# A change to a kernel

A Trainium2 kernel in raw Bass. Each change is traced through the code before it is run; then its result is given, and at the end why.

## The inputs

From the reference program:

~~~python
kernel_name = 'mk_xattn_ffn_d2_seqx_r8_9327f2'
~~~

The reference program's inputs, by name, type and shape:

~~~text
x: float32 [128, 64, 128]
ctx_1024: float32 [128, 64, 128]
L0_xattn_Wq: float32 [128, 128]
L0_xattn_bq: float32 [128]
L0_xattn_Wo: float32 [128, 128]
L0_xattn_bo: float32 [128]
L0_ffn_centroids: float32 [64, 128]
L0_ffn_expert_biases: float32 [64]
L0_ffn_Ws_up: float32 [128, 64]
L0_ffn_Ws_down: float32 [64, 128]
L0_ffn_W_up: float32 [64, 128, 64]
L0_ffn_W_down: float32 [64, 64, 128]
L1_xattn_Wq: float32 [128, 128]
L1_xattn_bq: float32 [128]
L1_xattn_Wk: float32 [128, 128]
L1_xattn_bk: float32 [128]
L1_xattn_Wv: float32 [128, 128]
L1_xattn_bv: float32 [128]
L1_xattn_Wo: float32 [128, 128]
L1_xattn_bo: float32 [128]
L1_ffn_weight: float32 [128, 128]
L1_ffn_ln_gamma: float32 [128]
L1_ffn_ln_beta: float32 [128]
~~~

## The kernel

This version passes the check below. Parts that the changes do not touch are left out, as marked.

~~~python
from contextlib import ExitStack
import numpy as np
import concourse.bass as bass
from concourse import mybir
F32 = mybir.dt.float32
F32R = mybir.dt.float32r
BF16 = mybir.dt.bfloat16
F16 = mybir.dt.float16
I32 = mybir.dt.int32
ALU = mybir.AluOpType
ACT = mybir.ActivationFunctionType
AX = mybir.AxisListType
P = 128
S = 64
D = 128
TILES = 64
H = 16
# ... lines 18 to 20 left out
PAIRS = E // 2 + 1
# ... lines 22 to 27 left out
def at_least(eng, sem, value):
    if isinstance(value, int) and value <= 0:
        return
    eng.wait_ge(sem, value)
def wait_apart(eng, sem, value, idle):
    at_least(eng, sem, value)
    if not isinstance(value, int):
        eng.sem_inc(idle, 1)
def pipeline(eng, count, lag, unroll, step, looped=None):
# ... lines 37 to 39 left out
    looped = count if looped is None else looped
    with eng.Fori(first // unroll, looped // unroll) as g:
        for r in range(unroll):
            step(g * unroll + r, r)
    for t in range(looped, count + lag):
# ... lines 45 to 53 left out
def attention(nc, cst, dram, x, ctxT, x_res, raw, held, norms, routing, sem, n_tiles=TILES):
    peeled = 16
    looped = n_tiles - 16
    pieces = looped // 4 - peeled // 4
    piece = PAIRS * P // pieces
    with ExitStack() as mem:
        def sb(name, shape, dt=F32):
            return mem.enter_context(nc.sbuf_tensor(name, shape, dt))
        def psum(name, shape, dt=F32):
            return mem.enter_context(nc.psum_tensor(name, shape, dt))
# ... lines 64 to 68 left out
        xcT = sb("xcT", [P, 4, 2, P])
# ... lines 70 to 72 left out
        prob = sb("prob", [P, 2, H, S])
# ... lines 74 to 91 left out
        pj = psum("pj", [P, 4, P])
        pt_in = pj[:, 3, :]
        pj_aff = pj[:, 0:2, :].rearrange("p a (b e) -> p (a b) e", e=E)
        ps = psum("ps", [P, 4, 512])[:, :, 0:4 * S].rearrange("p g (h k) -> p g h k", k=S)
        ppT = psum("ppT", [P, 8, P])
# ... lines 97 to 108 left out
        turned = sem("a_turned")
        turned_out = sem("a_turned_out")
        projected = sem("a_projected")
# ... lines 112 to 130 left out
        high = sem("a_high")
        idle = {e: sem(f"a_idle_{e}") for e in ("dve", "sp", "pool")}
# ... lines 133 to 146 left out
        raw_read = sem("a_raw_read")
# ... lines 148 to 151 left out
        first = [(cst["ident"][:], dram["ident"]), (cst["Wq"][:], dram["Wq"]), (cst["bqc"][:], dram["bq"].unsqueeze(1))]
# ... lines 153 to 162 left out
        with nc.Block() as block:
            @block.sync
            def _(sp):
                def step(t, r):
                    if not live(t, 0, n_tiles):
                        return
                    wait_apart(sp, projected, t - 3, idle["sp"])
                    wait_apart(sp, stats, 2 * (t - 3), idle["sp"])
                    sp.dma_start(x_res[:, bass.ds(t, 1), :], x[bass.ds(t, 1)].rearrange("a p d -> p a d")).then_inc(loaded[r], 16)
                    sp.dma_start(xcT[:, r, 1, :], ctxT[:, bass.ds(t * P, P)]).then_inc(loaded[r], 16)
# ... lines 173 to 187 left out
                def up_rows(q):
                    return (raw[:, 0, 16 * q * FH:16 * (q + 1) * FH].rearrange("p (e f) -> p e f", f=FH),
                            dram["W_up"][16 * q:16 * (q + 1)].rearrange("e d f -> d e f"))
                def down_rows(k, q):
                    return (raw[64 * k:64 * k + 64, 1, 16 * q * P:16 * (q + 1) * P].rearrange("f (j d) -> f j d", d=D),
                            dram["W_down"].rearrange("(j k) f d -> k f j d", k=2)[k][:, 16 * q:16 * (q + 1)])
                weight_loads = {
                    5: [up_rows(0)], 6: [up_rows(1)], 7: [up_rows(2)], 8: [up_rows(3)],
                    9: [down_rows(0, 0)], 10: [down_rows(1, 0)], 11: [down_rows(0, 1)], 12: [down_rows(1, 1)],
                    13: [(raw[:, 0, E // 2 * P:E // 2 * P + FH], dram["Ws_up"]), (raw[0:FH, 1, E // 2 * P:], dram["Ws_down"])],
                }
                pipeline(sp, n_tiles, peeled, 4, step, looped)
                sp.wait_ge(raw_landed, 16 * 10)
                sp.wait_ge(tables_landed, 16 * len(tables))
                routing.store(sp, 0, 0)
                sp.wait_ge(routing.stored, 16)
                for i in range(routing.SPREAD):
                    routing.spread_gates(sp, 0, i)
            @block.vector
            def _(dve):
                def stats_of(t, r):
                    at_least(dve, loaded[r], t // 4 * 32 + 32 if isinstance(t, int) else (t - r) * 8 + 32)
                    wait_apart(dve, rstd_done, 2 * (t - 1), idle["dve"])
                    nc.vector.bn_stats(st[:, r % 2, :], x_res[:, bass.ds(t, 1), :]).then_inc(stats, 1)
                def aggregate(t, r):
                    wait_apart(dve, stats, 2 * t + 1, idle["dve"])
                    nc.vector.bn_aggr(mv[:, r % 2, :], st[:, r % 2, :]).then_inc(stats, 1)
                def norm(t, r):
                    at_least(dve, rstd_done, 2 * t + 2)
                    at_least(dve, turned, t - 1)
                    nc.vector.tensor_scalar(xn[:, r % 2, :], x_res[:, bass.ds(t, 1), :], mv[:, r % 2, 0:1],
                                            rstd[:, r % 2, :], ALU.subtract, ALU.mult).then_inc(normed, 1)
                def row_max(t, r):
                    at_least(dve, scored, t + 1)
                    nc.vector.tensor_reduce(by_group(mx[:, r % 2, :]), ps, AX.X, ALU.max).then_inc(maxed, 1)
                def shift(t, r):
                    at_least(dve, maxed, t + 1)
                    at_least(dve, p_turned, 2 * (t - 1))
                    nc.vector.tensor_tensor(prob[:, r % 2].rearrange("p (g h) k -> p g h k", h=4), ps,
                                            by_group(mx[:, r % 2, :]).unsqueeze(3).to_broadcast([P, 4, 4, S]),
                                            ALU.subtract).then_inc(shifted, 1)
                def invert_sum(t, r):
                    at_least(dve, weighed, t + 1)
                    nc.vector.reciprocal(rden[:, r % 2, :], po[:, :, 8]).then_inc(recip, 1)
                def scale_out(t, r):
                    at_least(dve, recip, t + 1)
                    at_least(dve, o_turned, t - 1)
                    nc.vector.tensor_tensor(o[:, r % 2], po[:, :, 0:8], rden[:, r % 2, :].unsqueeze(2).to_broadcast([P, H, HD]),
                                            ALU.mult).then_inc(scaled, 1)
                def add_out(t, r):
                    at_least(dve, wo_done, t + 1)
                    at_least(dve, biased, t + 1)
                    nc.vector.tensor_tensor(x_res[:, bass.ds(t, 1), :], x_res[:, bass.ds(t, 1), :], po_out.unsqueeze(1),
                                            ALU.add).then_inc(added, 1)
                def route(t, r):
                    if not isinstance(t, int):
                        return
                    if t in late:
                        late[t]()
                    if t == 10:
                        at_least(dve, added, 4)
                        norms.take_stats(x_res, 0)
                    if t == 11:
                        norms.aggregate(dve, 0, idle["dve"])
                    if t == looped + 5:
                        routing.top_of(dve, 0)
                    if t == looped + 6:
                        routing.mark(dve, 0, (0, 1))
                    if t == looped + 7:
                        routing.mark(dve, 0, (2, 3))
                    if t == looped + 8:
                        routing.compare(dve, 0)
                    if looped + 9 <= t < looped + 13:
                        routing.invert(dve, 0, t - (looped + 9))
                    if t == looped + 14:
# ... lines 263 to 270 stand in the diff
                    nc.vector.tensor_reduce(wabs[:], wt_raw, AX.X, ALU.add, apply_absolute_value=True).then_inc(w_chain, 1)
                    dve.wait_ge(w_turned, 1)
                    nc.vector.tensor_copy(cst["w1T"][:], ppT[:, 4:8, :]).then_inc(w_out, 1)
                def weight_mean():
                    dve.wait_ge(w_summed, 1)
                    nc.vector.tensor_scalar(cst["beta"][:], p_beta, 1.0 / (D * D), None, ALU.mult).then_inc(w_chain, 1)
                    dve.wait_ge(w_chain, 2)
                    nc.vector.tensor_scalar(wrec[:], cst["beta"][:], 1e-5, None, ALU.add).then_inc(w_chain, 1)
                def weight_inverse():
                    dve.wait_ge(w_chain, 3)
                    nc.vector.reciprocal(wabs[:], wrec[:]).then_inc(w_chain, 1)
                def weight_round():
                    dve.wait_ge(w_chain, 4)
                    nc.vector.tensor_scalar(cst["wt"][:], wt_raw, wabs[:], 1.5 * 2 ** 23, ALU.mult, ALU.add).then_inc(w_chain, 1)
                def weight_upper():
                    dve.wait_ge(w_chain, 5)
                    nc.vector.tensor_scalar(cst["wt"][:], cst["wt"][:], 1.5 * 2 ** 23, 1.0, ALU.subtract, ALU.min).then_inc(w_chain, 1)
                def weight_lower():
                    dve.wait_ge(w_chain, 6)
                    nc.vector.tensor_scalar(cst["wt"][:], cst["wt"][:], -1.0, None, ALU.max)
                late = {4: weight_sums, 5: weight_mean, 6: weight_inverse, 7: weight_round, 8: weight_upper, 9: weight_lower}
                def step(t, r):
                    if isinstance(t, int) and t == 3:
                        dve.wait_ge(bias_made, 1)
                        nc.vector.tensor_copy(cst["boe"][:], ppT[:, 0, :])
                        nc.vector.tensor_copy(cst["centT"][:], ppT[:, 1, 0:E]).then_inc(bias_out, 1)
                    turn(t, r)
                    if isinstance(t, int) and t == 0:
                        dve.wait_ge(first_landed, 16 * len(first))
                        nc.vector.tensor_copy(bqB[:], cst["bqc"][:].to_broadcast([P, P])).then_inc(broadcast, 1)
                    if isinstance(t, int) and t == 1:
                        dve.wait_ge(second_landed, 16 * len(second))
                        nc.vector.tensor_copy(cst["maskq"][:].rearrange("p a q -> p (a q)"), mask_raw[:, 0:2 * P])
                        nc.vector.tensor_copy(cst["maskk"][:].rearrange("p h k -> p (h k)"), mask_raw[:, 2 * P:]).then_inc(masked, 1)
                    if isinstance(t, int) and t == 5:
                        dve.wait_ge(o_bias_made, 1)
                        nc.vector.tensor_copy(braw[:, 2:4, :], p_bias.unsqueeze(1).to_broadcast([3, 2, D])).then_inc(o_bias_out, 1)
                    if isinstance(t, int) and t == n_tiles + 1:
                        at_least(dve, norms.normed, 1)
                        norms.take_stats(x_res, 1)
                    if isinstance(t, int) and t == n_tiles + 2:
                        norms.aggregate(dve, 1, idle["dve"])
                nc.vector.memset(cst["ones"][:], 1.0)
                nc.vector.memset(cst["mhalf"][:], -0.5).then_inc(preset_dve, 1)
                nc.vector.memset(cst["ones3"][:], 1.0)
                nc.vector.memset(cst["bias3"][:], 0.0)
                nc.vector.memset(cst["first_rows"][:], 0.0).then_inc(spread_bv, 1)
                dve.wait_ge(spread_bv, 1)
                nc.vector.memset(cst["first_rows"][:, 0:2], 1.0)
                pipeline(dve, n_tiles, peeled, 4, step, looped)
            @block.gpsimd
            def _(pool):
                nc.gpsimd.memset(raw[:, :, E // 2 * P:], 0.0).then_inc(raw_padded, 1)
                nc.gpsimd.memset(vx[:], 0.0).then_inc(preset, 1)
                pool.wait_ge(preset, 1)
                for d in range(2):
                    nc.gpsimd.memset(vx[64 * d:64 * d + 64, :, :, :, d, 8], 1.0).then_inc(preset, 1)
                pool.wait_ge(preset, 3)
                def expand(t, k):
                    at_least(pool, qk_out, t + 1)
                    at_least(pool, scored, t - 1)
                    nc.gpsimd.tensor_tensor(kx[:, k], qkT[:, k, 1].unsqueeze(2).to_broadcast([P, 2, 4, S]),
# ... lines 333 to 342 stand in the diff
                    if isinstance(t, int) and t == 2:
                        pool.wait_ge(second_landed, 16 * len(second))
                    if isinstance(t, int) and t == 5:
                        pool.wait_ge(bias_out, 1)
                    if live(t, 3, n_tiles):
                        expand(t - 3, (r - 3) % 2)
                    if live(t, 0, n_tiles):
                        at_least(pool, stats, 2 * t + 2)
                        wait_apart(pool, normed, t - 1, idle["pool"])
                        nc.gpsimd.tensor_scalar(ve[:, r % 2, :], mv[:, r % 2, 1:2], 1e-5, None, ALU.add).then_inc(rstd_done, 1)
                        at_least(pool, rstd_done, 2 * t + 1)
                        nc.gpsimd.tensor_tensor(rstd[:, r % 2, :], ve[:, r % 2, :], cst["mhalf"][:], ALU.pow).then_inc(rstd_done, 1)
                    if live(t, 5, n_tiles):
                        at_least(pool, normed, t - 4)
                        nc.gpsimd.tensor_tensor(x_res[:, bass.ds(t - 5, 1), :], x_res[:, bass.ds(t - 5, 1), :],
                                                cst["boe"][:].unsqueeze(1), ALU.add).then_inc(biased, 1)
                    if isinstance(t, int) and t in bias_parts:
                        bias_parts[t]()
                    if isinstance(t, int) and t == 12:
                        norms.roots(pool, cst["mhalf"], 0, idle["pool"])
                    if isinstance(t, int) and t == 13:
# ... lines 364 to 371 stand in the diff
                        routing.fourth_powers(pool, nc.gpsimd, "pool", 0, (0,))
                    if isinstance(t, int) and t == looped + 6:
                        routing.fourth_powers(pool, nc.gpsimd, "pool", 0, (1,))
                    if isinstance(t, int) and t == looped + 7:
                        routing.denominator(pool, nc.gpsimd, "pool", 0)
                    if isinstance(t, int) and t == looped + 8:
                        routing.low_part(pool, 0, 0)
                    if isinstance(t, int) and t == looped + 13:
                        routing.weights(pool, nc.gpsimd, "pool", 0)
                    if isinstance(t, int) and t == looped + 15:
                        routing.gates_of(pool, nc.gpsimd, "pool", 0)
                def part(level):
                    return cst["ident"][0:3, level:level + 1]
                def bias_high():
                    pool.wait_ge(tables_landed, 16 * len(tables))
                    pool.wait_ge(o_bias_out, 1)
                    nc.gpsimd.tensor_scalar(braw[:, 0:2, :], braw[:, 0:2, :], float(S), None, ALU.mult).then_inc(parts, 1)
                    pool.wait_ge(parts, 1)
                    nc.gpsimd.tensor_copy(bpart[:], braw).then_inc(parts, 1)
                def bias_rest():
                    pool.wait_ge(parts, 2)
                    nc.gpsimd.tensor_tensor(braw, braw, bpart[:], ALU.subtract).then_inc(parts, 1)
                def bias_first():
                    nc.gpsimd.tensor_scalar(cst["bias3"][0:3], bpart[:], part(0), None, ALU.mult).then_inc(parts, 1)
                def bias_middle():
                    pool.wait_ge(parts, 4)
                    nc.gpsimd.tensor_copy(bpart[:], braw).then_inc(parts, 1)
                    pool.wait_ge(parts, 5)
                    nc.gpsimd.tensor_tensor(braw, braw, bpart[:], ALU.subtract).then_inc(parts, 1)
                def bias_add():
                    pool.wait_ge(parts, 6)
                    nc.gpsimd.tensor_scalar(bpart[:], bpart[:], part(1), None, ALU.mult).then_inc(parts, 1)
                def bias_add_on():
                    pool.wait_ge(parts, 7)
                    nc.gpsimd.tensor_tensor(cst["bias3"][0:3], cst["bias3"][0:3], bpart[:], ALU.add).then_inc(parts, 1)
                def bias_low():
                    pool.wait_ge(parts, 8)
                    nc.gpsimd.tensor_scalar(bpart[:], braw, part(2), None, ALU.mult).then_inc(parts, 1)
                def bias_low_on():
                    pool.wait_ge(parts, 9)
                    nc.gpsimd.tensor_tensor(cst["bias3"][0:3], cst["bias3"][0:3], bpart[:], ALU.add).then_inc(parts, 1)
                bias_parts = {looped: bias_high, looped + 1: bias_rest, looped + 2: bias_first, looped + 3: bias_middle,
                              looped + 9: bias_add, looped + 10: bias_add_on, looped + 11: bias_low, looped + 12: bias_low_on}
                pipeline(pool, n_tiles, peeled, 4, step, looped)
                routing.await_turned(pool, 0)
                norms.norm(pool, x_res, cst["mhalf"], 1, idle["pool"])
            @block.scalar
            def _(act):
                with nc.allow_non_contiguous_dma("biases by column, 128 words each"):
                    for dst, src in first:
                        act.dma_start(dst, src).then_inc(first_landed, 16)
                    act.wait_ge(preset_dve, 1)
                    nc.scalar.activation(warm[:], cst["mhalf"][:], ACT.Exp)
                    for dst, src in second:
                        act.dma_start(dst, src).then_inc(second_landed, 16)
                act.wait_ge(first_landed, 16 * len(first))
                def probs_out(t, r):
                    at_least(act, p_turned, 2 * t + 1)
                    at_least(act, weighed, t - 1)
                    nc.scalar.copy(pT[:, r % 2, 0:4], ppT[:, 0:4, :]).then_inc(p_out, 1)
                def probs_out_on(t, r):
                    at_least(act, p_turned, 2 * t + 2)
                    nc.scalar.copy(pT[:, r % 2, 4:8], ppT[:, 4:8, :]).then_inc(p_out, 1)
                def turned_copy(t, r):
                    at_least(act, turned, t + 1)
# ... lines 437 to 443 stand in the diff
                        routing.affinities_out(act, pj_aff, 0)
                def o_copy(t, r):
                    at_least(act, o_turned, t + 1)
                    at_least(act, wo_done, t - 1)
                    nc.scalar.copy(oT[:, r % 2], po_turned).then_inc(o_out, 1)
                def qk_copy(t, r):
                    at_least(act, projected, t + 1)
                    at_least(act, scored, t - 1)
                    nc.scalar.activation(qkT[:, r % 2].rearrange("p i b q -> p i (b q)"), pj[:, 0:2, :], ACT.Identity,
                                         bias=cst["bqc"][:]).then_inc(qk_out, 1)
                def v_copy(t, r):
                    if isinstance(t, int) and t == 0:
                        act.wait_ge(preset, 3)
                    at_least(act, weighed, t - 3)
                    for b in range(2):
                        for d in range(2):
                            ins = nc.scalar.copy(vx[64 * d:64 * d + 64, r % 4, :, b, d, 0:8],
                                                 pj[64 * b:64 * b + 64, 2, :].rearrange("p (a c d) -> p a c d", c=2, d=8)[:, :, d, :])
                    ins.then_inc(v_out, 1)
                def exponent(t, r):
                    at_least(act, shifted, t + 1)
                    nc.scalar.activation(prob[:, r % 2], prob[:, r % 2], ACT.Exp).then_inc(exped, 1)
                act.sem_inc(high, peeled)
                def high_part(t, k):
                    if isinstance(t, int):
                        return
                    if k == 0:
                        at_least(act, raw_landed, 16 * 10)
                    cols = bass.ds(((t - k) // 4 - peeled // 4) * piece + (k % 2) * (piece // 2), piece // 2)
                    nc.scalar.copy(cst[("wuh", "wdh")[k // 2]][:, cols], raw[:, k // 2, cols]).then_inc(high, 1)
                order = ((high_part, 0), (turned_copy, 2), (probs_out, 5), (o_copy, 6), (probs_out_on, 5), (exponent, 4), (qk_copy, 2),
                         (v_copy, 2))
                turn = in_order(order, n_tiles)
                def step(t, r):
                    turn(t, r)
                    if isinstance(t, int) and t == n_tiles + 2:
                        routing.gates_copy(act, pj, 0)
                    if isinstance(t, int) and t == n_tiles + 4:
                        act.wait_ge(preset_dve, 1)
                        nc.scalar.activation(warm[:], cst["mhalf"][:], ACT.Silu)
                pipeline(act, n_tiles, peeled, 4, step, looped)
            @block.tensor
            def _(pe):
                def scores(t, r):
                    at_least(pe, shifted, t)
                    at_least(pe, keys, t + 1)
                    if isinstance(t, int) and t == 0:
                        pe.wait_ge(masked, 1)
                    for half in range(2):
                        for b in range(2):
                            for g in range(4):
                                rows = slice(32 * g, 32 * g + 32)
                                nc.tensor.matmul(ps[64 * b:64 * b + 64, g, :, 32 * half:32 * half + 32],
                                                 cst["maskq"][rows, half, 64 * b:64 * b + 64], cst["maskk"][rows],
                                                 start=(half == 0), stop=False)
                    for g in range(4):
                        rows = slice(32 * g, 32 * g + 32)
                        for b in range(2):
                            ins = nc.tensor.matmul(ps[64 * b:64 * b + 64, g], qkT[rows, r % 2, 0, b], kx[rows, r % 2, b],
                                                   start=False, stop=True)
                    ins.then_inc(scored, 1)
                def turn_probs(t, r):
                    at_least(pe, exped, t + 1)
                    at_least(pe, p_out, 2 * t - 1)
                    for j in range(4):
                        ins = nc.tensor.transpose(ppT[:, j, :], prob[:, r % 2, 2 * j:2 * j + 2].rearrange("p a k -> p (a k)"),
                                                  cst["ident"][:])
                    ins.then_inc(p_turned, 1)
                def turn_probs_on(t, r):
                    at_least(pe, p_out, 2 * t)
                    for j in range(4, 8):
                        ins = nc.tensor.transpose(ppT[:, j, :], prob[:, r % 2, 2 * j:2 * j + 2].rearrange("p a k -> p (a k)"),
                                                  cst["ident"][:])
                    ins.then_inc(p_turned, 1)
                def turn_in(t, r):
                    at_least(pe, normed, t + 1)
                    at_least(pe, v_out, t)
                    if isinstance(t, int) and looped <= t < looped + 2:
                        routing.turn_pair(pj, t - looped)
                    if isinstance(t, int) and t == looped + 2:
                        routing.affinities(pe, pj_aff, 0)
                    nc.tensor.transpose(pt_in, xn[:, r % 2, :], cst["ident"][:]).then_inc(turned, 1)
                def turn_o(t, r):
# ... lines 527 to 538 stand in the diff
                    at_least(pe, added, t)
                    for j in range(8):
                        for b in range(2):
                            q = slice(64 * b, 64 * b + 64)
                            ins = nc.tensor.matmul(po[q, 2 * j:2 * j + 2, :], pT[:, r % 2, j, q], vx[:, r % 4, j, b], start=True, stop=True)
                    ins.then_inc(weighed, 1)
                def out_project(t, r):
                    at_least(pe, o_out, t + 1)
                    nc.tensor.matmul(po_out, oT[:, r % 2], cst["Wo"][:], start=True, stop=True).then_inc(wo_done, 1)
                order = ((weigh, 6), (turn_probs, 5), (turn_in, 2), (turn_probs_on, 5), (turn_o, 6), (project, 2),
                         (out_project, 6), (scores, 3))
                turn = in_order(order, n_tiles)
                def step(t, r):
                    if isinstance(t, int) and t == 0:
                        pe.wait_ge(preset_dve, 1)
                        for k in range(WARMING):
                            nc.tensor.matmul(ps[:, k % 4, 0:2].rearrange("p h k -> p (h k)"), cst["ones"][:], cst["ones"][:],
                                             start=True, stop=True)
                        pe.wait_ge(first_landed, 16 * len(first))
                    if isinstance(t, int) and t == 5:
                        pe.wait_ge(bias_out, 1)
                        pe.wait_ge(w_out, 1)
                    if isinstance(t, int) and t == 6:
                        pe.wait_ge(o_bias_out, 1)
                    turn(t, r)
                    if isinstance(t, int) and t == 2:
                        pe.wait_ge(third_landed, 16 * len(third))
                        pe.wait_ge(broadcast, 1)
                        nc.tensor.matmul(ppT[:, 0, :], bqB[:], cst["Wo"][:], start=True, stop=False)
                        nc.tensor.matmul(ppT[:, 0, :], cst["ones"][0:1, :], borow[:], start=False, stop=True)
                        nc.tensor.transpose(ppT[:, 1, 0:E], cent[:], cst["ident"][0:E, 0:E]).then_inc(bias_made, 1)
                    if isinstance(t, int) and t == 3:
                        pe.wait_ge(weights_landed, 16 * len(late_weights))
                        for k in range(4):
                            ins = nc.tensor.transpose(ppT[:, 4 + k, :], w1[:, k, :], cst["ident"][:])
                        ins.then_inc(w_turned, 1)
                    if isinstance(t, int) and t == 4:
                        pe.wait_ge(w_chain, 1)
                        nc.tensor.matmul(p_beta, cst["ones"][:], wabs[:], start=True, stop=True).then_inc(w_summed, 1)
                    if isinstance(t, int) and t == 5:
                        pe.wait_ge(w_chain, 2)
                        nc.tensor.matmul(p_bias, bv1col[:].to_broadcast([P, 3]), cst["w1T"][:, 3, :], start=True, stop=False)
                        nc.tensor.matmul(p_bias, cst["ones"][0:1, 0:3], bo1row[:], start=False, stop=True).then_inc(o_bias_made, 1)
                    if isinstance(t, int) and t == n_tiles + 2:
                        pe.wait_ge(v_out, n_tiles)
                        routing.turn_gates(pe, pj, 0)
                pipeline(pe, n_tiles, peeled, 4, step, looped)
class ChunkNorm:
    def __init__(self, nc, mem, sem):
        self.nc = nc
        sb = lambda name, shape: mem.enter_context(nc.sbuf_tensor(name, shape, F32))
        self.st = sb("r_st", [P, 4, 6])
        self.mv = sb("r_mv", [P, 4, 2])
        self.ve = sb("r_ve", [P, 4])
        self.rstd = sb("r_rstd", [P, 4])
        self.xc = sb("r_xc", [P, 4, D])
        self.xn = sb("r_xn", [P, 4, D])
        self.stats = sem("r_stats")
        self.rstd_done = sem("r_rstd")
        self.centred = sem("r_centred")
        self.normed = sem("r_normed")
    def take_stats(self, x_res, c):
        for j in range(4):
            ins = self.nc.vector.bn_stats(self.st[:, j, :], x_res[:, bass.ds(c * 4 + j, 1), :])
        ins.then_inc(self.stats, 1)
    def aggregate(self, dve, c, idle):
        wait_apart(dve, self.stats, 2 * c + 1, idle)
        for j in range(4):
            ins = self.nc.vector.bn_aggr(self.mv[:, j, :], self.st[:, j, :])
        ins.then_inc(self.stats, 1)
    def norm(self, pool, x_res, half, c, idle):
        self.roots(pool, half, c, idle)
        self.centre(x_res, c)
        self.scale(pool, c, idle)
    def roots(self, pool, half, c, idle):
# ... lines 614 to 618 left out
    def centre(self, x_res, c):
        ops = self.nc.gpsimd
        ops.tensor_tensor(self.xc[:], x_res[:, bass.ds(c * 4, 4), :], self.mv[:, :, 0:1].to_broadcast([P, 4, D]),
                          ALU.subtract).then_inc(self.centred, 1)
# ... lines 623 to 627 left out
class Routing:
    SPREAD = 4
    def __init__(self, nc, mem, sem, cst, raw, norms):
        self.nc, self.cst, self.norms = nc, cst, norms
        spare = raw.rearrange("p a c -> p (a c)")
# ... lines 633 to 665 left out
        self.turned_out = sem("r_turned_out")
# ... lines 667 to 684 left out
        self.idle = {e: sem(f"r_idle_{e}") for e in ("dve", "act", "pool", "sp", "pe")}
    def turn_in(self, pe, pt, c):
        at_least(pe, self.norms.normed, c + 1)
        at_least(pe, self.g_out, c)
        for j in range(4):
            ins = self.nc.tensor.transpose(pt[:, j, :], self.norms.xn[:, j, :], self.cst["ident"][:])
        ins.then_inc(self.turned, 1)
    def turn_pair(self, pt, k):
        for j in range(2):
            ins = self.nc.tensor.transpose(pt[:, j, :], self.norms.xn[:, 2 * k + j, :], self.cst["ident"][:])
        if k == 1:
            ins.then_inc(self.turned, 1)
    def pair_out(self, pt, k):
        self.nc.scalar.copy(self.xs[:, 2 * k:2 * k + 2, :], pt[:, 0:2, :])
        ins = self.nc.scalar.copy(self.xh[:, 0, 256 * k:256 * k + 256], pt[:, 0:2, :].rearrange("p j t -> p (j t)"))
        ins.then_inc((self.half_out, self.turned_out)[k], 1)
# ... lines 701 to 705 left out
    def high_part(self, act, pt, b):
        self.nc.scalar.copy(self.xh[:, b, :], pt[:].rearrange("p j t -> p (j t)")).then_inc(self.turned_out, 1)
    def low_part(self, pool, c, b):
        wait_apart(pool, self.turned_out, c + 1, self.idle["pool"])
        self.nc.gpsimd.tensor_tensor(self.xl[:, b, :], self.xs.rearrange("p j t -> p (j t)"), self.xh[:, b, :].bitcast(F32),
                                     ALU.subtract).then_inc(self.x_low, 1)
    def affinities(self, pe, pt_aff, c):
        at_least(pe, self.turned_out, c + 1)
# ... lines 714 to 771 left out
    def turn_gates(self, pe, pt, c):
        wait_apart(pe, self.gates, c + 1, self.idle["pe"])
        wait_apart(pe, self.aff_out, c + 1, self.idle["pe"])
        for j in range(4):
            ins = self.nc.tensor.transpose(pt[0:E, j, :], self.cw[:, j, :], self.cst["ident"][:])
# ... lines 777 to 789 left out
def experts(nc, cst, x_res, norms, routing, entry, y_mean, y_rstd, sem, chunks=TILES // 4):
# ... lines 791 to 795 left out
    with ExitStack() as mem:
        def sb(name, shape, dt=F32):
            return mem.enter_context(nc.sbuf_tensor(name, shape, dt))
        def psum(name, shape, dt=F32):
            return mem.enter_context(nc.psum_tensor(name, shape, dt))
# ... lines 801 to 808 left out
        py = psum("e_py", [P, 512])
# ... lines 810 to 824 left out
        idle = {e: sem(f"e_idle_{e}") for e in ("dve", "act", "pool", "sp", "pe")}
# ... lines 826 to 843 left out
        with nc.Block() as block:
            @block.gpsimd
            def _(pool):
# ... lines 847 to 849 left out
                def y_root(c):
                    after(y_stats, 2 * c + 2)
                    nc.gpsimd.tensor_scalar(y_ve[:], y_mv[:, :, 1:2], 1e-5, None, ALU.add).then_inc(y_eps, 1)
                    nc.gpsimd.tensor_tensor(y_mean[:, bass.ds(c * 4, 4)], y_mv[:, :, 0], cst["ones"][:, 0:4],
                                            ALU.mult).then_inc(y_rooted, 1)
                    after(y_eps, c + 1)
                    nc.gpsimd.tensor_tensor(y_rstd[:, bass.ds(c * 4, 4)], y_ve[:, :, 0], cst["mhalf"][:].to_broadcast([P, 4]),
                                            ALU.pow).then_inc(y_rooted, 1)
                def norm(c):
                    routing.await_turned(pool, c - 1)
                    norms.norm(pool, x_res, cst["mhalf"], c, idle["pool"])
                def step(n, r, chunk):
                    i = r % GROUPS
                    if live(n, 1, turns) and (r - 1) % GROUPS in low_by_pool:
# ... lines 864 to 866 left out
                        if (r - 1) % GROUPS == FULL:
                            nc.gpsimd.tensor_tensor(ml[k][:, 0, :], m[k][:, 0, :], mh[k][:, 0, :].bitcast(F32),
                                                    ALU.subtract).then_inc(m_low[1], 1)
                        else:
                            nc.gpsimd.tensor_tensor(flat(ml[k][:]), flat(m[k][:]), flat(mh[k][:]).bitcast(F32),
                                                    ALU.subtract).then_inc(m_low[1], 1)
# ... lines 873 to 875 left out
                    if exists(c + 1):
                        if i == 1:
                            routing.low_part(pool, c + 1, (r // GROUPS + 1) % 3)
# ... lines 879 to 890 left out
                    if i == 12 and exists(c + 2):
                        norm(c + 2)
# ... lines 893 to 914 left out
            def _(dve):
                def stats_of(c):
                    norms.take_stats(x_res, c)
                def aggregate(c):
                    norms.aggregate(dve, c, idle["dve"])
                def y_add(c):
                    at_least(dve, y_turned, c + 1)
                    nc.vector.tensor_tensor(x_res[:, bass.ds(c * 4, 4), :], x_res[:, bass.ds(c * 4, 4), :], pt[:],
                                            ALU.add).then_inc(y_added, 1)
                def y_stats_of(c):
                    wait_apart(dve, y_added, c + 1, idle["dve"])
                    wait_apart(dve, y_rooted, 2 * c + 2, idle["dve"])
                    for j in range(4):
                        ins = nc.vector.bn_stats(y_st[:, j, :], x_res[:, bass.ds(c * 4 + j, 1), :])
# ... lines 929 to 934 left out
                def step(n, r, chunk):
# ... lines 936 to 943 left out
                    if live(n, 1, turns) and (r - 1) % GROUPS in low_by_dve:
# ... lines 945 to 947 left out
                        nc.vector.tensor_tensor(flat(ml[k][:]), flat(m[k][:]), flat(mh[k][:]).bitcast(F32),
                                                ALU.subtract).then_inc(m_low[0], 1)
# ... lines 950 to 978 left out
                    if exists(c + 2):
                        if i == 11:
                            stats_of(c + 2)
                        if i == 12:
                            aggregate(c + 2)
# ... lines 984 to 1026 left out
            def _(pe):
                def turn_out(c):
                    at_least(pe, y_out, c + 1)
                    for j in range(4):
                        ins = nc.tensor.transpose(pt[:, j, :], yT[:, j * P:(j + 1) * P], cst["ident"][:])
                    ins.then_inc(y_turned, 1)
                def up(n, i, k, b):
                    for j in range(1 if i == FULL else 2):
                        w = slice((2 * i + j) * P, (2 * i + j) * P + P)
                        nc.tensor.matmul(pu[k][:, j, :], cst["wuh"][:, w], xh[:, b, :], start=True, stop=False)
                        nc.tensor.matmul(pu[k][:, j, :], cst["wul"][:, w], xh[:, b, :], start=False, stop=False)
                        ins = nc.tensor.matmul(pu[k][:, j, :], cst["wuh"][:, w], xl[:, b, :], start=False, stop=True)
                    ins.then_inc(up_done, 1)
                def down(n, i, k, c):
# ... lines 1041 to 1044 left out
                    for j, w in pairs:
                        nc.tensor.matmul(py[:], cst["wdh"][:, w], mh[k][:, j, :], start=(i == 0 and j == 0), stop=False)
                        nc.tensor.matmul(py[:], cst["wdl"][:, w], mh[k][:, j, :], start=False, stop=False)
                    await_low(pe, i, c)
                    for j, w in pairs:
                        ins = nc.tensor.matmul(py[:], cst["wdh"][:, w], ml[k][:, j, :], start=False, stop=(i == FULL))
# ... lines 1051 to 1076 left out
def dft_tables():
# ... lines 1078 to 1085 left out
    cols = lambda m: rows(m).T
    return {
        "dft": np.concatenate([cols(np.where(second[:, None], -sin, cos)), cols(np.where(second[:, None], cos, -sin))], 1),
# ... lines 1089 to 1091 left out
class Entry:
# ... lines 1093 to 1101 left out
    def norm_in(self, x_res, y_mean, y_rstd, n):
        for j in range(2):
            t = 2 * n + j
            ins = self.nc.vector.tensor_scalar(self.xn[:, n % 2, j], x_res[:, t, :], y_mean[:, t:t + 1], y_rstd[:, t:t + 1],
                                               ALU.subtract, ALU.mult)
        ins.then_inc(self.normed, 1)
def tail(nc, cst, entry, x_res, y_mean, y_rstd, xnT, amax, sem):
# ... lines 1109 to 1117 left out
    with ExitStack() as mem:
        def sb(name, shape, dt=F32):
            return mem.enter_context(nc.sbuf_tensor(name, shape, dt))
        def psum(name, shape):
            return mem.enter_context(nc.psum_tensor(name, shape, F32))
# ... lines 1123 to 1149 left out
        py = psum("l_py", [P, 2, D])
# ... lines 1151 to 1157 left out
        projected = sem("l_projected")
# ... lines 1159 to 1200 left out
        with nc.Block() as block:
# ... lines 1202 to 1238 left out
            def _(dve):
# ... lines 1240 to 1244 left out
                def shift(g):
                    dve.wait_ge(top, g + 1)
                    nc.vector.tensor_tensor(e[:], ext[:, :, 0:S], m8[:, :, TOP - DELAYS:TOP - DELAYS + 1].to_broadcast([P, 2, S]),
                                            ALU.subtract).then_inc(shifted, 1)
# ... lines 1249 to 1264 left out
                def invert_sum(g):
# ... lines 1266 to 1281 left out
                for s in range(STEPS):
                    g = group(s, 8)
                    if g is not None:
                        next_in(s)
                        top_of(g)
                        shift(g)
# ... lines 1288 to 1308 left out
                    if g is not None:
# ... lines 1310 to 1312 left out
                        invert_sum(g)
                        scale(g)
                    if on(s, 4):
# ... lines 1316 to 1318 left out
                        cols = slice(2 * H * (n % 4), 2 * H * (n % 4) + 2 * H)
                        nc.vector.tensor_reduce(sums[:, (n // 4) % 2, :, cols], pp[:, n % 2].rearrange("p c j (h d) -> p c (j h) d", d=HD),
# ... lines 1321 to 1344 left out
            def _(act):
                for s in range(STEPS):
# ... lines 1347 to 1351 left out
                    if on(s, 1):
                        n = s - 1
                        act.wait_ge(transformed, n + 1)
                        at_least(act, projected, 2 * (n - 1))
# ... lines 1356 to 1382 left out
                    if on(s, 2):
# ... lines 1384 to 1386 left out
                        for tiles in ((0, 1), (1, 2)) if n < APART else ((0, 2),):
                            some = slice(*tiles)
                            act.wait_ge(projected, 2 * n + tiles[1])
# ... lines 1390 to 1393 left out
            def _(pe):
                for s in range(STEPS):
# ... lines 1396 to 1403 left out
                    if g is not None:
                        pe.wait_ge(weights, g + 1)
                        at_least(pe, w_out, g)
                        nc.tensor.transpose(pw, w[:].rearrange("p b d -> p (b d)"), cst["ident"][:]).then_inc(w_turned, 1)
# ... lines 1408 to 1416 left out
                    if s == 1:
                        for j in range(4):
                            ins = nc.tensor.transpose(pd[:, j, :], entry.yT[:, j * P:(j + 1) * P], cst["ident"][:])
# ... lines 1420 to 1429 left out
                    if on(s, 13):
# ... lines 1431 to 1433 left out
                        for j in range(2):
                            ins = nc.tensor.transpose(pt[:, j, :], zn[:, n % 2, j, :], cst["ident"][:])
# ... lines 1436 to 1442 left out
                    if on(s, 2):
                        n = s - 2
                        pe.wait_ge(f_out, n + 1)
                        for j in range(2):
# ... lines 1447 to 1449 left out
                            nc.tensor.matmul(pq[:, j, 0:2, :], cst["first_rows"][:], cst["bias3"][:, 0:2, :], start=False,
                                             stop=True).then_inc(projected, 1)
# ... lines 1452 to 1462 left out
def ternary(nc, cst, x_res, xnT, amax, out, sem):
    CHUNKS = TILES // 4
    BY_DVE = (0, 1, 5, 9, 13)
    with ExitStack() as mem:
        def sb(name, shape, dt=F32):
            return mem.enter_context(nc.sbuf_tensor(name, shape, dt))
# ... lines 1469 to 1474 left out
        py = [mem.enter_context(nc.psum_tensor(f"t_py{i}", [P, 4, P], F32)) for i in range(4)]
# ... lines 1476 to 1484 left out
        with nc.Block() as block:
            @block.vector
            def _(dve):
                nc.vector.tensor_reduce(gcol[:], amax[:], AX.X, ALU.max).then_inc(chain, 1)
                dve.wait_ge(chain, 1)
                nc.vector.tensor_scalar(diag[:], cst["ident"][:], gcol[:], None, ALU.mult).then_inc(chain, 1)
# ... lines 1491 to 1540 left out
def host_tables():
    r = np.arange(S)
    return {
        "ident": np.eye(P, dtype=np.float32),
# ... lines 1545 to 1550 left out
def two_layers(nc, d, out):
    with ExitStack() as mem:
        def sb(name, shape, dt=F32):
            return mem.enter_context(nc.sbuf_tensor(name, shape, dt))
        def sem(name):
            return mem.enter_context(nc.semaphore(name))
        shapes = {
            "ident": ([P, P], F32), "hmask": ([P, 4], F32), "maskq": ([P, 2, P], BF16),
            "maskk": ([P, 4, S // 2], BF16), "ones": ([P, P], F32), "mhalf": ([P, 1], F32),
            "Wq": ([D, D], F32), "Wo": ([D, D], F32), "bqc": ([P, 1], F32), "boe": ([P, D], F32),
# ... lines 1561 to 1565 left out
        cst = {name: sb(name, shape, dt) for name, (shape, dt) in shapes.items()}
# ... lines 1567 to 1574 left out
        with ExitStack() as ffn:
            for name in ("wuh", "wul", "wdh", "wdl"):
                cst[name] = ffn.enter_context(nc.sbuf_tensor(name, [P, PAIRS * P], F32R))
            raw = ffn.enter_context(nc.sbuf_tensor("raw", [P, 2, PAIRS * P], F32))
            norms = ChunkNorm(nc, ffn, sem)
            routing = Routing(nc, ffn, sem, cst, raw, norms)
            attention(nc, cst, d, x, d["ctxT"], x_res, raw, held, norms, routing, sem)
# ... lines 1582 to 1585 left out
        ternary(nc, cst, x_res, xnT2, amax, out.rearrange(rows, p=2), sem)
_NAMES = {
    "x": "x", "ctx": "ctx_1024", "Wq": "L0_xattn_Wq", "bq": "L0_xattn_bq", "Wo": "L0_xattn_Wo", "bo": "L0_xattn_bo",
# ... lines 1589 to 1613 left out
~~~

## The check

Each version is built for the chip and then run in the instruction-level simulator with its race detector on. The run must end, and the outputs must be finite and agree with the reference within bounds. A version can fail by a data race, a semaphore race, a deadlock, NaN or inf, wrong values, a read of memory that it has not written, or a refusal by the build. The simulator fills memory that was never written with NaN and refuses most reads of bytes that still belong to an earlier tile. The race detector takes semaphore waits and drains, with what follows from them, as order. Queue order serves between TensorE's matmuls and transposes, except in the row-tile case below; on another engine it does not order a compute instruction's write after an earlier compute instruction's read, whatever the distance. It also counts as data races, when nothing orders them, two engines on one PSUM bank and 32-partition quadrant, reads included; two matmuls from different row tiles of one tiling mode into one bank and quadrant; and two Pool instructions in which different Q7 cores both read or both write the same 16 partitions, the cores being counted from each operand's start partition. A wait on an engine's compute instruction covers its earlier compute instructions. Most reads of SBUF or PSUM bytes last written under another tensor's name are refused, padding included.

## Change 1, to the kernel above

~~~diff
--- before.py
+++ after.py
@@ -263,8 +263,8 @@
                         routing.add_up(dve, 0)
                         routing.add_eps(dve, 0)
                         routing.normalise(dve, 0)
-                order = ((invert_sum, 6), (scale_out, 6), (shift, 4), (norm, 1), (stats_of, 0), (aggregate, 0),
-                         (add_out, 6), (route, 0), (row_max, 3))
+                order = ((invert_sum, 6), (scale_out, 6), (shift, 4), (norm, 1), (add_out, 6), (stats_of, 0),
+                         (aggregate, 0), (route, 0), (row_max, 3))
                 turn = in_order(order, n_tiles)
                 def weight_sums():
                     dve.wait_ge(weights_landed, 16 * len(late_weights))
@@ -333,10 +333,10 @@
                                             cst["hmask"][:].unsqueeze(1).unsqueeze(3).to_broadcast([P, 2, 4, S]),
                                             ALU.mult).then_inc(keys, 1)
                 def low_part(t, k):
-                    cols = bass.ds((t // 4 - peeled // 4) * piece, piece)
-                    wait_apart(pool, high, t + 2 * k + 2, idle["pool"])
-                    nc.gpsimd.tensor_tensor(cst[("wul", "wdl")[k]][:, cols], raw[:, k, cols],
-                                            cst[("wuh", "wdh")[k]][:, cols].bitcast(F32), ALU.subtract).then_inc(raw_read, 1)
+                    cols = bass.ds((t // 4 - peeled // 4) * piece + (k % 2) * (piece // 2), piece // 2)
+                    wait_apart(pool, high, t + k + 1, idle["pool"])
+                    nc.gpsimd.tensor_tensor(cst[("wul", "wdl")[k // 2]][:, cols], raw[:, k // 2, cols],
+                                            cst[("wuh", "wdh")[k // 2]][:, cols].bitcast(F32), ALU.subtract).then_inc(raw_read, 1)
                 def step(t, r):
                     if isinstance(t, int) and t == 0:
                         pool.wait_ge(preset_dve, 1)
@@ -364,8 +364,8 @@
                         norms.centre(x_res, 0)
                     if isinstance(t, int) and t == 14:
                         norms.scale(pool, 0, idle["pool"])
-                    if not isinstance(t, int) and r % 2 == 1:
-                        low_part(t - r, r // 2)
+                    if not isinstance(t, int):
+                        low_part(t - r, r)
                     if isinstance(t, int) and t == looped + 4:
                         routing.ends(pool, nc.gpsimd, "pool", 0)
                     if isinstance(t, int) and t == looped + 5:
@@ -437,7 +437,7 @@
                     at_least(act, projected, t - 3)
                     nc.scalar.copy(xcT[:, r % 4, 0, :], pt_in).then_inc(turned_out, 1)
                     if isinstance(t, int) and t == looped:
-                        act.wait_ge(raw_read, looped // 2 - peeled // 2)
+                        act.wait_ge(raw_read, looped - peeled)
                     if isinstance(t, int) and looped <= t < looped + 2:
                         routing.pair_out(pj, t - looped)
                     if isinstance(t, int) and t == looped + 2:
@@ -527,12 +527,12 @@
                     at_least(pe, scaled, t + 1)
                     nc.tensor.transpose(po_turned, o[:, r % 2].rearrange("p h d -> p (h d)"), cst["ident"][:]).then_inc(o_turned, 1)
                 def project(t, r):
-                    at_least(pe, turned_out, t + 1)
                     at_least(pe, loaded[r % 4], (t // 4) * 32 + 32 if isinstance(t, int) else (t - r % 4) * 8 + 32)
                     if isinstance(t, int) and looped <= t < looped + 3:
                         pe.wait_ge((routing.half_out, routing.turned_out, routing.aff_out)[t - looped], 1)
-                    nc.tensor.matmul(pj[:, 0:2, :], cst["Wq"][:], xcT[:, r % 4], start=True, stop=True)
-                    nc.tensor.matmul(pj[:, 2, :], xcT[:, r % 4, 1, :], cst["Wq"][:], start=True, stop=True).then_inc(projected, 1)
+                    nc.tensor.matmul(pj[:, 2, :], xcT[:, r % 4, 1, :], cst["Wq"][:], start=True, stop=True)
+                    at_least(pe, turned_out, t + 1)
+                    nc.tensor.matmul(pj[:, 0:2, :], cst["Wq"][:], xcT[:, r % 4], start=True, stop=True).then_inc(projected, 1)
                 def weigh(t, r):
                     at_least(pe, p_out, 2 * t + 2)
                     at_least(pe, v_out, t + 1)
~~~

### Trace

1. The hunks in order.
 - DVE `order`: `(add_out, 6)` moves from after `aggregate` to before `stats_of`. Touches `x_res`, `po_out`, semaphores `added`, `wo_done`, `biased`.
 - Pool `low_part`: half pieces, `k` from 0 to 3, wait `high >= t + k + 1`. Touches `wul`, `wdl`, `raw`, `wuh`, `wdh`, `raw_read`.
 - Pool `step`: `low_part(t - r, r)` on every looped trip instead of odd ones.
 - ACT `turned_copy`: the `raw_read` target at t = looped becomes `looped - peeled`.
 - PE `project`: the V matmul into `pj[:, 2, :]` goes first, then the wait on `turned_out`, then the two-slice matmul into `pj[:, 0:2, :]`, which now carries `projected`.

2. DVE order. Could `add_out` now wait for something later in the same DVE step? In step t it handles tile t-6 and needs `wo_done >= t-5` and `biased >= t-5`.
 - `wo_done` comes from `out_project`, which needs `o_out`, then `o_turned`, then `scaled`. `scale_out` of that tile is still earlier in the same DVE step.
 - Ahead of `out_project` on PE stand `turn_in` of tile t-2, whose `normed` came in DVE step t-1, and `turn_probs` of tile t-5, whose `exped` follows the `shift` of DVE step t-1.
 - `biased` for tile t-6 is Pool step t-1, which asks for `stats >= 2(t-1)+2`, given by `aggregate` in DVE step t-1.
 
 None of these needs `stats_of(t)` or `aggregate(t)`. There is no cycle. At t = 10, `take_stats` wants `added >= 4` and `add_out(4)` has already been issued, so that only gets easier.

3. DVE data. `add_out` writes `x_res` tile t-6 while the moved neighbours read tile t, and `norm` reads tile t-1. Different slices are involved. The read of `po_out` follows `wo_done`, and the next `weigh` waits `added >= t` on that count. Closed.

4. Pool pieces. Does the split cover the same columns as the producer's? `pieces` is 48//4 - 16//4 = 8, with `looped` = 48 and `peeled` = 16. ACT writes `(k % 2) * (piece // 2)` with length `piece // 2` for k = 0..3, table `("wuh", "wdh")[k // 2]`. Pool uses the same expression with its own k.
 - First trip t = 16, r = 0: Pool handles the `wul` first half and waits `high >= 17`. ACT starts with `sem_inc(high, peeled)` = 16 and one increment per step, so 17 is the completion of `high_part` with k = 0 in step 16.
 - Middle trip t = 31, r = 3: base 28, k = 3, wait 32, which is ACT's k = 3 in step 31.
 - Last trip t = 47: wait 48, the final value, 16 + 32.
 
 Each wait meets exactly the producer of its piece, and `raw` is covered because ACT waits `raw_landed >= 160` before the k = 0 copy of each group. The operands are SBUF, legal for Pool, with the same bitcast as earlier. Closed.

5. Does Pool's wait in every step close a cycle with ACT? Pool in step t waits for ACT's first operation of step t, so for ACT step t-1 to be issued and that copy done. ACT step t-1 needs `shifted`, `projected` and the turned results of steps up to t-1. From Pool those need `keys` and `rstd_done` of steps up to t-1, given before the `low_part` of step t. No cycle appears.

6. `raw_read` count. There are 32 increments, one for each looped trip, and the target is 48 - 16 = 32. Previously 16 against 24 - 8 = 16. ACT reaches that wait at t = 48, when the Pool loop can finish without it. Closed.

7. `project`, first the buffers. `pj = psum("pj", [P, 4, P])` in fp32 is 4 * 128 * 4 = 2048 bytes per partition, which is one PSUM bank by the Trainium skill's PSUM page. `pt_in = pj[:, 3, :]`, so the transposed input, the V result and the Q/K result all sit in that one bank, over all four quadrants. The destination columns 2 and 3 differ, but the skill's page says a different address in the same bank and quadrant still collides.

8. Does the moved matmul destroy V data of the previous tile? `turn_in(t)` waits `v_out >= t` earlier on the PE queue, and `v_copy` is the last ACT reader of `pj[:, 2, :]`. `qk_copy` precedes it on ACT. So the overwriting is ordered. The signal `projected` is now on the second matmul, and the skill says matmuls complete in program order, so it still covers the V result. Of `xcT`, the V matmul reads only `xcT[:, r % 4, 1, :]`, loaded by DMA and covered by `loaded[r % 4]`, whose wait stays ahead. It does not read slot 0, which `turned_copy` fills. Both data questions close.

9. The remaining question: what orders the V matmul against ACT's read of `pt_in` in the same bank? The reader is `nc.scalar.copy(xcT[:, r % 4, 0, :], pt_in).then_inc(turned_out, 1)`, released by `at_least(act, turned, t + 1)`, and `turned` is raised by the PE transpose. Before the change `at_least(pe, turned_out, t + 1)` stood ahead of both matmuls. Now it stands after the first.
 - First trip: PE step 2 runs `turn_in(0)`, raising `turned` to 1, then goes to `project(0)`; tiles for `turn_probs_on` and `turn_o` do not exist yet. `loaded[0] >= 32` is already satisfied, since `stats_of(0)` needed it. The V matmul then starts while ACT, released by the same transpose, copies `pj[:, 3, :]`. No semaphore separates them.
 - Middle trip, step t = 20: between `turn_in(18)` and `project(18)` come `turn_probs_on(15)`, waiting `p_out >= 30`, and `turn_o(14)`, waiting `scaled >= 15`. `p_out` = 30 is the copy of tile 14, in ACT step 19, ahead of the `turned_copy(18)` of ACT step 20. `scaled` = 15 comes from DVE after `weighed` of tile 14, which PE issued before the transpose. Neither implies `turned_copy(18)`.
 - Tiles 48 to 50: `half_out`, `turned_out` and `aff_out` of routing are waited on before the V matmul, and ACT issues `pair_out` after `turned_copy`, so for 48 and 49 the read is covered. That exception does not help tile 0.

10. Weighing. Steps 2 to 6 close on their counts and step 8 on `v_out`. Step 9 does not close: a TensorE write and a ScalarE read of one bank and the same quadrants are unordered, from the first tile and in nearly every tile. The check counts that as a data race whatever the timing, and here the two are released nearly together. The forecast is a data race on the `pj` bank, between the V matmul of `project` and the copy in `turned_copy`.

Verdict before the run: it fails with a data race (chance of passing: 3 in 100).

### Result

The version failed with a data race.

~~~text
PsumBankConflict: PSUM bank conflict (core 0): Activation READ(pj) and the earlier PE WRITE(pj) both use PSUM bank 0, partitions 0-31, and nothing orders them: the earlier instruction is PE instruction #11 and engine Activation is only synchronized with PE instructions through #10.
Prior Instruction I-2707 :  PE Matmult wait:S[a_loaded0]>=32 out=[dt.float32@pj_set+256:[[512, 128], [1, 128]]] in=[dt.float32@Wq_set:[[128, 128], [1, 128]], dt.float32@xcT_set+128:[[1024, 128], [1, 128]]] start_tensor_calc=True stop_tensor_calc=True tile_size=(128, 128) tile_position=(0, 0) 
Current Instruction I-1845 : ACT TensorCopy wait:S[a_turned]>=1 out=[dt.float32@xcT_set:[[1024, 128], [1, 128]]] in=[dt.float32@pj_set+384:[[512, 128], [1, 128]]]  update:S[a_turned_out]++1
~~~

## Trying a fix

Step 9 found this: I-2707 is the V matmul on `loaded0` >= 32, writing `pj` from element 256, and I-1845 is `turned_copy` on `turned` >= 1, reading from 384. Placing V before the transpose lets `turned` cover it, still ahead of the `turned_out` wait.

~~~diff
--- before.py
+++ after.py
@@ -519,4 +519,6 @@
                     at_least(pe, normed, t + 1)
                     at_least(pe, v_out, t)
+                    at_least(pe, loaded[r % 4], (t // 4) * 32 + 32 if isinstance(t, int) else (t - r % 4) * 8 + 32)
+                    nc.tensor.matmul(pj[:, 2, :], xcT[:, r % 4, 1, :], cst["Wq"][:], start=True, stop=True)
                     if isinstance(t, int) and looped <= t < looped + 2:
                         routing.turn_pair(pj, t - looped)
@@ -528,8 +530,6 @@
                     nc.tensor.transpose(po_turned, o[:, r % 2].rearrange("p h d -> p (h d)"), cst["ident"][:]).then_inc(o_turned, 1)
                 def project(t, r):
-                    at_least(pe, loaded[r % 4], (t // 4) * 32 + 32 if isinstance(t, int) else (t - r % 4) * 8 + 32)
                     if isinstance(t, int) and looped <= t < looped + 3:
                         pe.wait_ge((routing.half_out, routing.turned_out, routing.aff_out)[t - looped], 1)
-                    nc.tensor.matmul(pj[:, 2, :], xcT[:, r % 4, 1, :], cst["Wq"][:], start=True, stop=True)
                     at_least(pe, turned_out, t + 1)
                     nc.tensor.matmul(pj[:, 0:2, :], cst["Wq"][:], xcT[:, r % 4], start=True, stop=True).then_inc(projected, 1)
~~~

`v_out` >= t puts the V matmul after every ACT read of the previous tile, and the transpose's `turned` puts it before `turned_copy`. Routing's printed uses of `pj` at tiles 48 to 50 stay in slices 0 and 1, and `projected` still covers V. `loaded` is awaited before V, and `normed` already needs that load, so no cycle appears. A fault hidden in the reordered `add_out` or the halved `low_part` is the main remaining risk. Chance of passing: 90 in 100.

The patched version passed the check.

The pass confirms that V, queued before the transpose, is ordered against ACT's copy; no chip ran the patched version. The patch cures the fault and keeps V ahead of the `turned_out` wait. The transpose now queues behind V; the `loaded` wait ahead of it is already met, since `normed` needs that load. Putting the `turned_out` wait before both matmuls in `project` would also order the pair, but would give up that early start.

## Why change 1 failed

The rule that decides the case, in the check and the Trainium skill's PSUM page, goes by bank and 32-partition quadrant, so disjoint columns do not help. Before the change, `at_least(pe, turned_out, t + 1)` stood ahead of both matmuls and kept V behind ACT's copy.

A chip is exposed too: the PSUM page reports that a TensorE write overlapping a ScalarE read of one bank and quadrant raises `PSUM_COLLISION`, the run ends with status 1004, and the reader mostly gets wrong data. Whether the two overlap in a given run is timing; not run.

The trace in hindsight. Step 9 decided it; steps 7 and 8 supplied the shared bank and ruled out a lost V result. Step 8's wait on `v_out` also carries the patched version, where it stands ahead of V.

Step 2 reaches the right result, but its remark that the wait at t = 10 only gets easier is wrong. `(add_out, 6)` stands before `(route, 0)` in both orders, and `added >= 4` counts tiles 0 to 3, the last of which is added in step 9, so the change alters nothing there.

Step 5 is right about what Pool's wait covers, since `order` puts `(high_part, 0)` first, but its list is incomplete. For k = 0 that copy also waits `at_least(act, raw_landed, 16 * 10)`, so Pool's wait hangs on that too. From Pool, `biased` is needed as well, since `weigh` waits `added` and `add_out` waits `biased`; Pool gives it before `low_part` in its step. The absence of a cycle there agrees with the patched version, which keeps that Pool code unchanged.

The counts hold: 8 pieces, `high` 17, 32 and 48, `raw_read` 32, `p_out` 30. `looped` = 48 and `peeled` = 16 follow from `attention`'s printed lines. The pass of the patched version settles the doubts about the DVE order, the Pool halves and the new `raw_read` target in the simulator.

To carry over. When a TensorE matmul is moved ahead of a wait on another engine's copy, check whether its output shares a PSUM bank and quadrant with what that copy reads, even if its operands and columns do not depend on the copy. If it does, check whether another wait still orders the two.
